# A change to a kernel

A Trainium2 kernel in raw Bass for eight cores. Each change is traced through the code before it is run; then its result is given, and at the end why.

## The inputs

From the reference program:

~~~python
kernel_name = 'mk_prb_d1_jaxref_1024_c98eac'
def setup_inputs(seed: int = 0):
    np.random.seed(seed)
    _w = jnp.asarray
    def _L0_attn_setup():
        import jax, jax.numpy as jnp
        import numpy as np
        DIM = 1024
        HEADS = 16
        DIM_HEAD = 64
        INNER = HEADS * DIM_HEAD
        SEQ = 4096
        BATCH = 1
        key = jax.random.key(seed)
        ks = jax.random.split(key, 6)
        s = 0.02
        return {'x': jax.random.normal(ks[0], (BATCH, SEQ, DIM), dtype=jnp.float32), 'Wq': jax.random.normal(ks[1], (DIM, INNER), dtype=jnp.float32) * s, 'Wk': jax.random.normal(ks[2], (DIM, INNER), dtype=jnp.float32) * s, 'Wv': jax.random.normal(ks[3], (DIM, INNER), dtype=jnp.float32) * s, 'Wo': jax.random.normal(ks[4], (INNER, DIM), dtype=jnp.float32) * s, 'bo': jax.random.normal(ks[5], (DIM,), dtype=jnp.float32) * s}
    _L0_attn_in = _L0_attn_setup()
    def _L0_ffn_setup():
        import jax, jax.numpy as jnp
        import numpy as np
        D_MODEL = 1024
        FFN = 1024
        N_EXPERTS = 8
        N_SHARED = 1
        TOP_K = 2
        B, S = (2, 2048)
        def _swiglu(h):
            a, b = jnp.split(h, 2, axis=-1)
            return jax.nn.silu(a) * b
        key = jax.random.key(seed)
        ks = jax.random.split(key, 12)
        sc = 0.02
        return {'x': jax.random.normal(ks[0], (B, S, D_MODEL), dtype=jnp.float32), 'gate_w': jax.random.normal(ks[1], (D_MODEL, N_EXPERTS), dtype=jnp.float32) * sc, 'gate_b': jnp.zeros((N_EXPERTS,), dtype=jnp.float32), 'sw1': jax.random.normal(ks[2], (N_SHARED, D_MODEL, 2 * FFN), dtype=jnp.float32) * sc, 'sb1': jnp.zeros((N_SHARED, 2 * FFN), dtype=jnp.float32), 'sw2': jax.random.normal(ks[3], (N_SHARED, FFN, D_MODEL), dtype=jnp.float32) * sc, 'sb2': jnp.zeros((N_SHARED, D_MODEL), dtype=jnp.float32), 'rw1': jax.random.normal(ks[4], (N_EXPERTS, D_MODEL, 2 * FFN), dtype=jnp.float32) * sc, 'rb1': jnp.zeros((N_EXPERTS, 2 * FFN), dtype=jnp.float32), 'rw2': jax.random.normal(ks[5], (N_EXPERTS, FFN, D_MODEL), dtype=jnp.float32) * sc, 'rb2': jnp.zeros((N_EXPERTS, D_MODEL), dtype=jnp.float32)}
    _L0_ffn_in = _L0_ffn_setup()
    _d = {
        "L0_attn_x": _L0_attn_in["x"],
        "L0_attn_Wq": _L0_attn_in["Wq"],
        "L0_attn_Wk": _L0_attn_in["Wk"],
        "L0_attn_Wv": _L0_attn_in["Wv"],
        "L0_attn_Wo": _L0_attn_in["Wo"],
        "L0_attn_bo": _L0_attn_in["bo"],
        "L0_ffn_gate_w": _L0_ffn_in["gate_w"],
        "L0_ffn_gate_b": _L0_ffn_in["gate_b"],
        "L0_ffn_sw1": _L0_ffn_in["sw1"],
        "L0_ffn_sb1": _L0_ffn_in["sb1"],
        "L0_ffn_sw2": _L0_ffn_in["sw2"],
        "L0_ffn_sb2": _L0_ffn_in["sb2"],
        "L0_ffn_rw1": _L0_ffn_in["rw1"],
        "L0_ffn_rb1": _L0_ffn_in["rb1"],
        "L0_ffn_rw2": _L0_ffn_in["rw2"],
        "L0_ffn_rb2": _L0_ffn_in["rb2"],
    }
    _x0 = _d["L0_attn_x"]
    _d["L0_attn_x"] = jax.random.normal(jax.random.fold_in(jax.random.key(seed), 1), (32, 2048, 1024), dtype=_x0.dtype)
    del _x0
    return _d
~~~

## The kernel

This version passes the check below. Parts that the changes do not touch are left out, as marked.

~~~python
from contextlib import ExitStack
import numpy as np
import ml_dtypes
import concourse.bass as bass
import concourse.mybir as mybir
from concourse.bass_utils import run_bass_kernel_spmd
import concourse.bass_utils as _bu
if not getattr(_bu, "_ldw_patched", False):
    _orig_run_command = _bu.run_command
    def _run_command_ldw(argv, **kw):
        argv = ["--enable-ldw-opt=true" if a == "--enable-ldw-opt=false" else a
                for a in argv]
        return _orig_run_command(argv, **kw)
    _bu.run_command = _run_command_ldw
    _bu._ldw_patched = True
F32 = mybir.dt.float32
BF16 = mybir.dt.bfloat16
I32 = mybir.dt.int32
AF = mybir.ActivationFunctionType
ALU = mybir.AluOpType
AX = mybir.AxisListType
N_CORES = 8
SEQ = 2048
D = 1024
NSEQ = 4
NT = SEQ // 128
EPS = 1e-5
BETA = 0.125
TOK = NSEQ * SEQ
BLK = 256
GRP = BLK // 128
HELD = 3
NBLK = 2 * TOK // BLK + 7
NQ = NBLK * BLK // 128
SPARE = 512
class Sig:
    def __init__(self, nc, ctx, name, table):
        self.sem = ctx.enter_context(nc.semaphore(name))
        self.n = 0
        self.table = table.setdefault(name, {})
    def mark(self, key, by=1):
        self.n += by
        self.table[key] = self.n
        return by
    def at(self, key):
        return self.table.get(key, 1)
def build_once(counts):
    n_seq = NSEQ
    nc = bass.Bass("TRN2", target_bir_lowering=False)
    x = nc.dram_tensor("x", [n_seq, SEQ, D], F32, kind="ExternalInput").ap()
    out = nc.dram_tensor("out", [TOK + SPARE, D], F32, kind="ExternalOutput").ap()
    wq = nc.dram_tensor("wq_pre", [8, 128, 8, 128], F32, kind="ExternalInput").ap()
    wk = nc.dram_tensor("wk_pre", [8, 128, 8, 128], F32, kind="ExternalInput").ap()
    wv = nc.dram_tensor("wv", [D, D], F32, kind="ExternalInput").ap()
    wo = nc.dram_tensor("wo", [D, D], F32, kind="ExternalInput").ap()
    bo = nc.dram_tensor("bo", [1, D], F32, kind="ExternalInput").ap()
    gw = nc.dram_tensor("gw_pre", [128, 8, 8], F32, kind="ExternalInput").ap()
    gb = nc.dram_tensor("gb", [1, 8], F32, kind="ExternalInput").ap()
    w1 = nc.dram_tensor("sw1_pre", [8, 128, 8, 2, 128], F32, kind="ExternalInput").ap()
    b1 = nc.dram_tensor("sb1_pre", [128, 16], F32, kind="ExternalInput").ap()
    w2 = nc.dram_tensor("sw2_pre", [8, 128, D], F32, kind="ExternalInput").ap()
    rw1 = nc.dram_tensor("rw1_pre", [1024, 16384], F32, kind="ExternalInput").ap()
    rb1 = nc.dram_tensor("rb1_pre", [1024, 16], F32, kind="ExternalInput").ap()
    rw2 = nc.dram_tensor("rw2_pre", [1024, 8192], F32, kind="ExternalInput").ap()
    rw1c = nc.dram_tensor("rw1_bf16", [1024, 16384], BF16).ap()
    rw2c = nc.dram_tensor("rw2_bf16", [1024, 8192], BF16).ap()
    xn_d = nc.dram_tensor("xn_rows", [TOK + SPARE, D], BF16).ap()
    slot_d = nc.dram_tensor("slot_rows", [128 * NQ, 2], I32).ap()
    rb2 = nc.dram_tensor("rb2", [8, D], F32, kind="ExternalInput").ap()
    sb2 = nc.dram_tensor("sb2", [1, D], F32, kind="ExternalInput").ap()
# ... lines 71 to 88 left out
    ident_h = nc.inline_tensor(np.eye(128, dtype=np.float32), name="identf")
# ... lines 90 to 92 left out
    with ctx:
        reserve = 212800
        nc.alloc_sbuf_tensor("manual_reserve", [128, reserve], mybir.dt.uint8)
        base = 16512
        off = [0]
        def sb(name, shape, dtype):
            nbytes = int(np.prod(shape[1:])) * (2 if dtype == BF16 else 4)
            o = (off[0] + 63) // 64 * 64
            t = nc.alloc_sbuf_tensor_at(name, shape, dtype, offset=base + o)
            off[0] = o + nbytes
            return t
        identf = sb("identf_sb", [128, 128], F32)
# ... lines 105 to 129 left out
        cw = sb("cw", [128, NT, 8], F32)
        cwT = sb("cwT", [10, SEQ], BF16)
# ... lines 132 to 138 left out
        AVT = sb("AVT", [128, 8, SEQ], BF16)
# ... lines 140 to 156 left out
        QT = sb("QT", [128, 2, SEQ], BF16)
        KT = sb("KT", [128, 2, SEQ], BF16)
# ... lines 159 to 209 left out
        pA = nc.alloc_psum_tensor("pA", [128, 2048], F32)
        pB = nc.alloc_psum_tensor("pB", [128, 2048], F32)
        def bank(i):
            return (pA if i < 4 else pB)[:, (i % 4) * 512:(i % 4) * 512 + 512]
        def pair(i):
            return (pA if i < 2 else pB)[:, (i % 2) * 1024:(i % 2) * 1024 + 1024]
        def sig(name):
            return Sig(nc, ctx, name, counts)
# ... lines 218 to 234 left out
        wq_in = [sig(f"wq_in{i}") for i in range(2)]
        wk_in = [sig(f"wk_in{i}") for i in range(2)]
# ... lines 237 to 249 left out
        cwT_ps = sig("cwT_ps")
# ... lines 251 to 259 left out
        v_sb = sig("v_sb")
# ... lines 261 to 271 left out
        top_dve = sig("top_dve")
# ... lines 273 to 275 left out
        cwT_done = sig("cwT_done")
        qk_sb = sig("qk_sb")
# ... lines 278 to 284 left out
        ry_sb = sig("ry_sb")
        slots = [(b, c) for b in range(4) for c in range(4 * b + 4)]
        block_end = [2 * (b + 1) * (b + 2) - 1 for b in range(4)]
        def skipped(i):
            b, c = slots[i]
            return max(0, c - 4 * b) * 128
        def diagonal(i):
            b, c = slots[i]
            return c >= 4 * b
        def back(hp, i, n):
            if i >= n:
                return hp, i - n
            return (hp - 1, i - n + 40) if hp > 0 else None
        def qk(k):
            return k % 2 == 0, slice((k // 2) * 512, (k // 2) * 512 + 512)
        def sync_prog(e):
            e.dma_start(out=identf[:, :], in_=ident_h.ap()).then_inc(first_in.sem, first_in.mark(0, 16))
            e.dma_start(out=gw_sb[:, :, :], in_=gw).then_inc(first_in.sem, first_in.mark("all", 16))
            def load_x(s, g):
                for i in range(4):
                    t, k = 4 * g + i, (g % 2) * 4 + i
                    e.dma_start(out=xr[:, k, :], in_=x[s, t * 128:(t + 1) * 128, :]).then_inc(
                        x_in[k].sem, x_in[k].mark((s, g), 16))
            def load_xo(s, t):
                k = t % 4
                e.dma_start(out=xo[:, k, :], in_=x[s, t * 128:(t + 1) * 128, :]).then_inc(
                    xo_in[k].sem, xo_in[k].mark((s, t), 16))
            load_x(0, 0)
            load_x(0, 1)
            e.dma_start(out=identb[:, :], in_=ident_bh.ap()).then_inc(const_in.sem, const_in.mark(1, 16))
            e.dma_start(out=below_sb[:, :], in_=below_h.ap()).then_inc(const_in.sem, const_in.mark(2, 16))
            e.dma_start(out=every_sb[:, :], in_=every_h.ap()).then_inc(const_in.sem, const_in.mark(3, 16))
            e.dma_start(out=tab_sb[:, :], in_=tab_h.ap()).then_inc(const_in.sem, const_in.mark(4, 16))
            e.dma_start(out=trimask[:, :], in_=tri_h.ap()).then_inc(const_in.sem, const_in.mark(5, 16))
            e.dma_start(out=gb_sb[:, :], in_=gb.rearrange("o e -> e o")).then_inc(const_in.sem, const_in.mark(9, 16))
            e.dma_start(out=payi[:, :, :, :], in_=token_h.ap().rearrange("p (a b c) -> p a b c", a=64, b=2)).then_inc(
                const_in.sem, const_in.mark(10, 16))
            e.dma_start(out=biasT[:, :], in_=b1).then_inc(const_in.sem, const_in.mark("all", 16))
            e.dma_start(out=slot_d, in_=spare_h.ap()).then_inc(spare_in.sem, spare_in.mark(0, 16))
            e.dma_start(out=xn_d[TOK:TOK + SPARE, :], in_=zero_h.ap()).then_inc(spare_in.sem, spare_in.mark("all", 16))
            for s in range(n_seq):
                if s > 0:
                    for k in range(4):
                        e.wait_ge(out_done[k].sem, out_done[k].at((s - 1, 12 + k)))
                    load_x(s, 1)
                for g in (2, 3):
                    e.wait_ge(xT_ps.sem, xT_ps.at((s, g - 2, 7)))
                    for i in range(4):
                        k = (g % 2) * 4 + i
                        e.wait_ge(xn_out[k].sem, xn_out[k].at((s, g - 2)))
                    load_x(s, g)
                e.wait_ge(s_done.sem, s_done.at((s, 7, 39)))
                if s + 1 < n_seq:
                    load_x(s + 1, 0)
                e.wait_ge(av_done.sem, av_done.at((s, 7, 39)))
                for t in range(4):
                    load_xo(s, t)
                for t in range(NT):
                    row = s * SEQ + t * 128
                    e.wait_ge(acc_y.sem, acc_y.at((s, t)))
                    e.dma_start(out=out[row:row + 128, :], in_=xo[:, t % 4, :]).then_inc(
                        out_done[t % 4].sem, out_done[t % 4].mark((s, t), 16))
                    if 2 <= t < NT - 2:
                        e.wait_ge(out_done[(t - 2) % 4].sem, out_done[(t - 2) % 4].at((s, t - 2)))
                        load_xo(s, t + 2)
        def pool_prog(e):
# ... lines 351 to 353 left out
            def load_qk(s, n):
                i = n % 2
                e.dma_start(out=wqb[:, i, :, :], in_=wq[n, :, :, :]).then_inc(wq_in[i].sem, wq_in[i].mark((s, n), 16))
                e.dma_start(out=wkb[:, i, :, :], in_=wk[n, :, :, :]).then_inc(wk_in[i].sem, wk_in[i].mark((s, n), 16))
            def load_w1(s, pr):
                i = pr % 2
                e.dma_start(out=w1b[:, i, :, :, :], in_=w1[pr, :, :, :, :]).then_inc(
                    w1_in[i].sem, w1_in[i].mark((s, pr), 16))
            def scatter(t):
                for k in range(2):
                    e.indirect_dma_start(
                        out=slot_d, out_offset=bass.IndirectOffsetOnAxis(ap=pos_i[:, k, t:t + 1], axis=0),
                        in_=payi[:, t, k, :], in_offset=None).then_inc(slot_out.sem, slot_out.mark((t, k), 16))
            mask = trimask[:, :]
            mask = bass.AP(mask.tensor, mask.offset, [list(mask.ap[0]), [0, 2], list(mask.ap[1])])
            def weights(s, hp):
                if hp == 0:
                    e.wait_ge(xnT_done.sem, xnT_done.at((s, 3, 7)))
                    e.wait_ge(gate_mm.sem, gate_mm.at((s, 3, 7)))
                    e.dma_start(out=wo_sb[:, :, :], in_=wo.rearrange("(c p) d -> p c d", p=128)).then_inc(
                        wo_in.sem, wo_in.mark(s, 16))
                if hp < 6:
                    e.wait_ge(p_done.sem, p_done.at((s, hp, 7)))
                    load_qk(s, hp + 2)
                elif hp == 7:
                    e.wait_ge(p_done.sem, p_done.at((s, 7, 7)))
                    load_w1(s, 0)
                    load_w1(s, 1)
                r0 = (s * 8 + hp) * 32
                e.dma_start(out=rw1c[r0:r0 + 32, :].rearrange("p (a b) -> p a b", b=2048),
                            in_=rw1[r0:r0 + 32, :].rearrange("p (a b) -> p a b", b=2048)).then_inc(
                    conv_in.sem, conv_in.mark((s, hp, 0), 16))
                e.dma_start(out=rw2c[r0:r0 + 32, :].rearrange("p (a b) -> p a b", b=2048),
                            in_=rw2[r0:r0 + 32, :].rearrange("p (a b) -> p a b", b=2048)).then_inc(
                    conv_in.sem, conv_in.mark((s, hp, 1), 16))
            for s in range(n_seq):
# ... lines 390 to 396 left out
                for g in range(4):
# ... lines 398 to 403 left out
                    if g == 0:
                        if s > 0:
                            e.wait_ge(y_done.sem, y_done.at((s - 1, NT - 1)))
                        e.memset(V_sb[:, :, :, 1, :], 1.0).then_inc(ones_set.sem, ones_set.mark(s))
                if s == 0:
                    e.wait_ge(const_in.sem, const_in.at("all"))
                for hp in range(8):
                    for i in range(40):
                        if diagonal(i):
                            o = skipped(i)
                            eb = expT[:, (40 * hp + i) % 8, :, o:o + 128]
                            e.wait_ge(exp_done.sem, exp_done.at((s, hp, i)))
                            e.tensor_tensor(eb, eb, mask, op=ALU.mult).then_inc(
                                mask_done.sem, mask_done.mark((s, hp, i)))
                        if i == 12:
                            weights(s, hp)
                        if last and (hp, i) == (2, 35):
                            e.wait_ge(spare_in.sem, spare_in.at("all"))
                            e.wait_ge(pay_done.sem, pay_done.at((s, 1)))
                            e.wait_ge(rank_dve.sem, rank_dve.at("pos"))
                        if last and hp > 2 and i in (13, 15, 17, 25, 27, 29, 31, 33):
                            scatter(8 * (hp - 3) + (i - 13) // 2 - (0 if i < 20 else 3))
                e.wait_ge(av_done.sem, av_done.at((s, 7, 39)))
                e.dma_start(out=w2b[:, :, :], in_=w2.rearrange("c p d -> p c d")).then_inc(
# ... lines 428 to 439 left out
            def load_w1(j):
                i = j % HELD
                e.indirect_dma_start(
                    out=rw1_sb[:, i, :], out_offset=None, in_=rw1c,
                    in_offset=bass.IndirectOffsetOnAxis(ap=wrow[:, j:j + 1], axis=0),
                    bounds_check=last_row, oob_is_err=False).then_inc(rw1_in[i].sem, rw1_in[i].mark((j, 0), 16))
                e.indirect_dma_start(
                    out=rb1_sb[:, i, :], out_offset=None, in_=rb1,
                    in_offset=bass.IndirectOffsetOnAxis(ap=wrow[:, j:j + 1], axis=0),
                    bounds_check=last_row, oob_is_err=False).then_inc(rw1_in[i].sem, rw1_in[i].mark(j, 16))
            def load_w2(j):
                i = j % HELD
                e.indirect_dma_start(
                    out=rw2_sb[i][:, :], out_offset=None, in_=rw2c,
                    in_offset=bass.IndirectOffsetOnAxis(ap=wrow[:, j:j + 1], axis=0),
                    bounds_check=last_row, oob_is_err=False).then_inc(rw2_in[i].sem, rw2_in[i].mark(j, 16))
            def load_x(j):
                i = j % 2
                for g in range(GRP):
                    e.indirect_dma_start(
                        out=xg[:, i, g, :], out_offset=None, in_=xn_d,
                        in_offset=bass.IndirectOffsetOnAxis(ap=sloti[:, GRP * j + g, 0:1], axis=0)).then_inc(
                        xg_in[i].sem, xg_in[i].mark((j, g), 16))
            def add_y(j):
                if j > 0:
                    e.wait_ge(ry_out.sem, 16 * GRP * j)
                for g in range(GRP):
                    e.wait_ge(ry_sb.sem, ry_sb.at((j, g)))
                    e.indirect_dma_start(
                        out=out, out_offset=bass.IndirectOffsetOnAxis(ap=sloti[:, GRP * j + g, 0:1], axis=0),
                        in_=ry[j % 2][:, g, :], in_offset=None, compute_op=ALU.add).then_inc(ry_out.sem, ry_out.mark((j, g), 16))
# ... lines 471 to 476 left out
            load_x(1)
            e.wait_ge(y_done.sem, y_done.at((n_seq - 1, NT - 1)))
            for j in range(1, HELD):
                load_w1(j)
# ... lines 481 to 501 left out
        def pe_prog(e):
            e.wait_ge(first_in.sem, first_in.at("all"))
            for s in range(n_seq):
                def turn_x(g, kc):
                    m = g * 8 + kc
                    if kc == 0:
                        e.wait_ge(xn_done.sem, xn_done.at((s, 4 * g + 3)))
                    if m >= 3:
                        e.wait_ge(xnf_done.sem, xnf_done.at((s, (m - 3) // 8, (m - 3) % 8)))
                    elif s > 0:
                        e.wait_ge(acc_y.sem, acc_y.at((s - 1, 12 + m // 2)))
                    for i in range(4):
                        mm = e.transpose(bank(m % 3)[:, i * 128:(i + 1) * 128],
                                         xr[:, (g % 2) * 4 + i, kc * 128:(kc + 1) * 128], identf[:, :])
                    mm.then_inc(xT_ps.sem, xT_ps.mark((s, g, kc)))
                def gate(g, kc):
                    e.wait_ge(xnf_done.sem, xnf_done.at((s, g, kc)))
                    if kc == 0 and g > 0:
                        e.wait_ge(glog_done.sem, glog_done.at((s, g - 1)))
                    e.matmul(bank(3)[0:8, :], gw_sb[:, kc, :], xnTf[:, kc, :], start=(kc == 0), stop=(kc == 7),
                             skip_group_check=True).then_inc(gate_mm.sem, gate_mm.mark((s, g, kc)))
                def turn_gate(g):
                    e.wait_ge(gsb_done.sem, gsb_done.at((s, g)))
                    for i in range(4):
                        mm = e.transpose(bank(3)[:, i * 8:i * 8 + 8], gsb[:, i * 128:(i + 1) * 128], identf[0:8, 0:8])
                    mm.then_inc(glT_ps.sem, glT_ps.mark((s, g)))
                def values(g, i):
                    t = 4 * g + i
                    if t == 0:
                        e.wait_ge(wv_in.sem, wv_in.at(s))
                    if t >= 2:
                        e.wait_ge(v_sb.sem, v_sb.at((s, t - 2)))
                    elif s > 0:
                        e.wait_ge(acc_y.sem, acc_y.at((s - 1, 14 + t)))
                    e.wait_ge(xnT_done.sem, xnT_done.at((s, g, 7)))
                    for kc in range(8):
                        for nb in range(2):
                            mm = e.matmul(pair(2 + t % 2)[:, nb * 512:(nb + 1) * 512],
                                          xnT[:, kc, t * 128:(t + 1) * 128],
                                          wv_sb[:, kc, nb * 512:(nb + 1) * 512],
                                          start=(kc == 0), stop=(kc == 7))
                    mm.then_inc(v_done.sem, v_done.mark((s, t)))
                for g in range(5):
                    for i in range(4):
# ... lines 546 to 555 left out
                        if g < 4 and i > 0:
                            gate(g, 2 * i)
                            gate(g, 2 * i + 1)
                def project(hp, k, kcs, to):
                    queries, tokens = qk(k)
                    w = wqb if queries else wkb
                    for kc in kcs:
                        mm = e.matmul(to, w[:, hp % 2, kc, :], xnT[:, kc, tokens], start=(kc == 0), stop=(kc == 7),
                                      skip_group_check=True)
                    if kcs[-1] == 7:
                        mm.then_inc(p_done.sem, p_done.mark((s, hp, k)))
                e.wait_ge(wq_in[0].sem, wq_in[0].at((s, 0)))
                e.wait_ge(wk_in[0].sem, wk_in[0].at((s, 0)))
                e.wait_ge(xnf_done.sem, xnf_done.at((s, 3, 7)))
                for k in range(8):
                    if k >= 3:
                        e.wait_ge(qk_sb.sem, qk_sb.at((s, 0, k - 3)))
                    project(0, k, range(8), bank(k % 3))
                def score(hp, i):
                    b, c = slots[i]
                    o = skipped(i)
                    sc = pair(i % 2)
                    if back(hp, i, 2) is not None:
                        e.wait_ge(exp_done.sem, exp_done.at((s,) + back(hp, i, 2)))
                    e.matmul(sc[:, o:512], KT[0:64, hp % 2, c * 128:(c + 1) * 128],
                             QT[0:64, hp % 2, b * 512 + o:(b + 1) * 512], start=True, stop=True, skip_group_check=True)
                    e.matmul(sc[:, 512 + o:1024], KT[64:128, hp % 2, c * 128:(c + 1) * 128],
                             QT[64:128, hp % 2, b * 512 + o:(b + 1) * 512], start=True, stop=True,
                             skip_group_check=True).then_inc(s_done.sem, s_done.mark((s, hp, i)))
                def av(hp, i):
                    b, c = slots[i]
                    o = skipped(i)
                    if c >= 4 * b:
                        e.wait_ge(mask_done.sem, mask_done.at((s, hp, i)))
                    else:
                        e.wait_ge(exp_done.sem, exp_done.at((s, hp, i)))
                    for hh in range(2):
                        u = 2 * (4 * hp + b) + hh
                        if c == 0 and u >= 3:
                            n, h = divmod(u - 3, 2)
                            e.wait_ge(avc_done.sem, avc_done.at((s, n // 4, n % 4, h)))
                        mm = e.matmul(bank(4 + u % 3)[:, o:512],
                                      V_sb[:, c, hp, hh:hh + 2, :].rearrange("p a d -> p (a d)"),
                                      expT[:, (40 * hp + i) % 8, hh, o:512], start=(c == 0), stop=(c == 4 * b + 3),
                                      skip_group_check=True)
                    mm.then_inc(av_done.sem, av_done.mark((s, hp, i)))
                e.wait_ge(v_sb.sem, v_sb.at((s, NT - 1)))
                e.wait_ge(glog_done.sem, glog_done.at((s, 3)))
                e.wait_ge(qk_sb.sem, qk_sb.at((s, 0, 7)))
                e.wait_ge(ones_set.sem, ones_set.at(s))
                for hp in range(8):
                    if hp < 7:
                        e.wait_ge(wq_in[(hp + 1) % 2].sem, wq_in[(hp + 1) % 2].at((s, hp + 1)))
                        e.wait_ge(wk_in[(hp + 1) % 2].sem, wk_in[(hp + 1) % 2].at((s, hp + 1)))
                    if hp > 0:
                        e.wait_ge(qk_sb.sem, qk_sb.at((s, hp, 7)))
                    for i in range(40):
                        score(hp, i)
                        ago = back(hp, i, 2)
                        if ago is not None:
                            if slots[ago[1]][1] == 1:
                                av(ago[0], ago[1] - 1)
                            if slots[ago[1]][1] > 0:
                                av(*ago)
                        if hp < 7 and i % 5 < 3:
                            k, r = divmod(i, 5)
                            if r == 0 and k > 0:
                                e.wait_ge(qk_sb.sem, qk_sb.at((s, hp + 1, k - 1)))
                            if s == n_seq - 1 and (hp, i) == (1, 20):
                                e.wait_ge(rank_dve.sem, rank_dve.at("within"))
                            if s == n_seq - 1 and (hp, i) == (1, 25):
                                e.wait_ge(rank_dve.sem, rank_dve.at("copied"))
                            project(hp + 1, k, range(3 * r, min(3 * r + 3, 8)), bank(7))
                        if s == n_seq - 1 and (hp, i) == (1, 19):
                            e.wait_ge(member_done.sem, member_done.at(0))
                            e.wait_ge(qk_sb.sem, qk_sb.at((s, 2, 3)))
                            e.matmul(bank(7), below_sb[:, :], member[:, :], start=True, stop=True,
                                     skip_group_check=True).then_inc(rank_ps.sem, rank_ps.mark("within"))
                        if s == n_seq - 1 and (hp, i) == (1, 24):
                            e.wait_ge(qk_sb.sem, qk_sb.at((s, 2, 4)))
                            e.matmul(bank(7), every_sb[:, :], member[:, :], start=True, stop=True,
                                     skip_group_check=True).then_inc(rank_ps.sem, rank_ps.mark("every"))
                av(7, 38)
                av(7, 39)
                for pr in range(8):
                    i = pr % 2
                    e.wait_ge(w1_in[i].sem, w1_in[i].at((s, pr)))
                    if pr > 0:
                        e.wait_ge(silu_done.sem, silu_done.at((s, pr - 1)))
                    else:
                        e.wait_ge(exp_done.sem, exp_done.at((s, 7, 39)))
                    for kc in range(8):
                        for nb in range(4):
                            mm = e.matmul(pA[:, nb * 512:(nb + 1) * 512], w1b[:, i, kc, 0, :],
                                          xnT[:, kc, nb * 512:(nb + 1) * 512], start=(kc == 0), stop=(kc == 7))
                    mm.then_inc(a_done.sem, a_done.mark((s, pr)))
                    if pr > 0:
                        e.wait_ge(g_done.sem, g_done.at((s, pr - 1)))
                    else:
                        e.wait_ge(avc_done.sem, avc_done.at((s, 7, 3, 1)))
                        e.wait_ge(top_dve.sem, top_dve.at((s, "cw")))
                        for t in range(NT):
                            mm = e.transpose(pB[0:8, t * 128:(t + 1) * 128], cw[:, t, :], identf[:, :])
                        mm.then_inc(cwT_ps.sem, cwT_ps.mark(s))
                        e.wait_ge(cwT_done.sem, cwT_done.at(s))
                    for kc in range(8):
                        for nb in range(4):
                            mm = e.matmul(pB[:, nb * 512:(nb + 1) * 512], w1b[:, i, kc, 1, :],
                                          xnT[:, kc, nb * 512:(nb + 1) * 512], start=(kc == 0), stop=(kc == 7))
                    mm.then_inc(b_done.sem, b_done.mark((s, pr)))
                e.wait_ge(silu_done.sem, silu_done.at((s, 7)))
                e.wait_ge(wo_in.sem, wo_in.at(s))
                e.wait_ge(avT_done.sem, avT_done.at((s, 7, 3)))
                e.wait_ge(bias_in.sem, bias_in.at("all"))
                for t in range(NT):
                    wp = pair(t % 4)
                    if t == 2:
# ... lines 673 to 688 left out
                    for nb in range(2):
                        mm = e.matmul(wp[:, nb * 512:(nb + 1) * 512], cwT[0:10, t * 128:(t + 1) * 128],
                                      rows_sb[0:10, nb * 512:(nb + 1) * 512], start=False, stop=True,
                                      skip_group_check=True)
                    mm.then_inc(y_done.sem, y_done.mark((s, t)))
            e.wait_ge(acc_y.sem, acc_y.at((n_seq - 1, NT - 1)))
            def turn(j):
                e.wait_ge(xg_in[j % 2].sem, xg_in[j % 2].at((j, GRP - 1)))
                for k in range(2):
# ... lines 698 to 702 left out
                    for i in range(4):
                        for g in range(GRP):
                            mm = e.transpose(to[:, i * BLK + g * 128:i * BLK + (g + 1) * 128],
                                             xg[:, j % 2, g, (4 * k + i) * 128:(4 * k + i + 1) * 128], identb[:, :])
                    mm.then_inc(xgT_ps.sem, xgT_ps.mark((j, k)))
            turn(0)
            for j in range(NBLK):
# ... lines 710 to 712 left out
                for pr in range(8):
# ... lines 714 to 717 left out
                    for kc in range(8):
                        c0 = kc * 2048 + pr * 128
                        mm = e.matmul(pA[:, ao:ao + BLK], rw1_sb[:, h, c0:c0 + 128], xgT[:, i, kc, :],
                                      start=(kc == 0), stop=(kc == 7))
                    mm.then_inc(ra_done.sem, ra_done.mark((j, pr)))
                    if n >= 2:
                        e.wait_ge(rg_done.sem, n - 1)
                    for kc in range(8):
                        c0 = kc * 2048 + 1024 + pr * 128
                        mm = e.matmul(pA[:, 1024 + ao:1024 + ao + BLK], rw1_sb[:, h, c0:c0 + 128], xgT[:, i, kc, :],
                                      start=(kc == 0), stop=(kc == 7))
                    mm.then_inc(rb_mm.sem, rb_mm.mark((j, pr)))
                if j + 1 < NBLK:
                    turn(j + 1)
                e.wait_ge(rw2_in[h].sem, rw2_in[h].at(j))
                e.wait_ge(rg_done.sem, rg_done.at((j, 7)))
                for g in range(GRP):
                    if j > 0:
                        e.wait_ge(ry_sb.sem, ry_sb.at((j - 1, g)))
                    for fc in range(8):
                        for nb in range(2):
                            mm = e.matmul(pair(2 + g)[:, nb * 512:(nb + 1) * 512],
                                          rgT[:, i, fc, g * 128:(g + 1) * 128],
                                          rw2_sb[h][:, fc * 1024 + nb * 512:fc * 1024 + (nb + 1) * 512],
                                          start=(fc == 0), stop=(fc == 7))
                    mm.then_inc(ry_done.sem, ry_done.mark((j, g)))
        def act_prog(e):
            def scale(s, g):
                e.wait_ge(stat_done.sem, stat_done.at((s, 4 * g + 3)))
                e.activation(lnv[:, :], mv[:, 4 * g:4 * g + 4, 1], AF.Ln, bias=epsc[:, :]).then_inc(
                    ln_done.sem, ln_done.mark((s, g)))
                e.wait_ge(ln_done.sem, ln_done.at((s, g)))
                e.activation(rstd[:, 4 * g:4 * g + 4], lnv[:, :], AF.Exp, scale=-0.5).then_inc(
                    rstd_done.sem, rstd_done.mark((s, g)))
# ... lines 752 to 815 left out
        def bc16(ap2d):
            return bass.AP(ap2d.tensor, ap2d.offset, [list(d) for d in ap2d.ap] + [[0, 8]])
        def ranks(e):
            def step(key):
                return rank_dve.sem, rank_dve.mark(key)
            def steady():
                e.wait_ge(rank_dve.sem, rank_dve.n)
# ... lines 823 to 835 left out
            def over_last(ap, n):
                return bass.AP(ap.tensor, ap.offset, [list(d) for d in ap.ap] + [[0, n]])
            def over_first(ap, n):
                d = [list(x) for x in ap.ap]
                return bass.AP(ap.tensor, ap.offset, [d[0], [0, n]] + d[1:])
            f1v = first[:, :, :].rearrange("p t x -> p x t")
            f2v = second[:, :, :].rearrange("p t x -> p x t")
            e.wait_ge(rank_ps.sem, rank_ps.at("within"))
            e.tensor_copy(rank[:, 2, :], bank(7)).then_inc(*step("within"))
            yield
            e.wait_ge(rank_ps.sem, rank_ps.at("every"))
            e.tensor_copy(rank[:, 0, :], bank(7)).then_inc(*step("copied"))
            yield
            steady()
# ... lines 850 to 892 left out
            steady()
            e.tensor_scalar(block_e, block_e, 7.0, 128.0, op0=ALU.min, op1=ALU.mult).then_inc(*step("w2"))
            steady()
            e.tensor_tensor(same[:, HELD:NBLK], block_e[:, HELD:NBLK], block_e[:, 0:NBLK - HELD],
# ... lines 897 to 903 left out
        def dve_prog(e):
# ... lines 905 to 908 left out
            e.memset(epsc[:, :], EPS).then_inc(dve_set.sem, dve_set.mark("eps"))
            e.memset(cwT[:, :], 1.0).then_inc(dve_set.sem, dve_set.mark("cwT"))
            def stats(s, t):
                g, i = divmod(t, 4)
                k = (g % 2) * 4 + i
                e.wait_ge(x_in[k].sem, x_in[k].at((s, g)))
                e.bn_stats(bn[:, i, 0, :], xr[:, k, 0:512]).then_inc(bn_done.sem, bn_done.mark((s, t, 0)))
                e.bn_stats(bn[:, i, 1, :], xr[:, k, 512:1024]).then_inc(bn_done.sem, bn_done.mark((s, t, 1)))
                e.wait_ge(bn_done.sem, bn_done.n)
                e.bn_aggr(mv[:, t, :], bn[:, i, :, :]).then_inc(stat_done.sem, stat_done.mark((s, t)))
            def normed(s, t):
                g, i = divmod(t, 4)
                k = (g % 2) * 4 + i
                e.wait_ge(rstd_done.sem, rstd_done.at((s, g)))
                e.tensor_scalar(xr[:, k, :], xr[:, k, :], mv[:, t, 0:1], rstd[:, t:t + 1],
                                op0=ALU.subtract, op1=ALU.mult).then_inc(xn_done.sem, xn_done.mark((s, t)))
# ... lines 925 to 928 left out
            for s in range(n_seq):
                def logits(g):
                    e.wait_ge(glT_ps.sem, glT_ps.at((s, g)))
                    e.tensor_copy(glog[:, 4 * g:4 * g + 4, :],
                                  bank(3)[:, 0:32].rearrange("p (a x) -> p a x", a=4)).then_inc(
                        glog_done.sem, glog_done.mark((s, g)))
                for g in range(4):
                    for kc in range(8):
# ... lines 937 to 939 left out
                        if g > 0:
                            e.wait_ge(gate_mm.sem, gate_mm.at((s, g - 1, kc)))
                            e.wait_ge(xnT_done.sem, xnT_done.at((s, g - 1, kc)))
                        e.tensor_copy(xnTf[:, kc, :], bank((g * 8 + kc) % 3)).then_inc(
                            xnf_done.sem, xnf_done.mark((s, g, kc)))
                        if g < 3:
# ... lines 946 to 959 left out
                    if (s, g) == (0, 0):
                        e.wait_ge(const_in.sem, const_in.at("all"))
                    e.tensor_scalar(gsb[:, :], bank(3)[0:8, :], gb_sb[:, :], None, op0=ALU.add).then_inc(
                        gsb_done.sem, gsb_done.mark((s, g)))
                logits(3)
                def evacuate(hp, k, frm):
                    queries, tokens = qk(k)
                    e.wait_ge(p_done.sem, p_done.at((s, hp, k)))
                    if queries:
                        e.tensor_scalar(QT[:, hp % 2, tokens], frm, BETA, None, op0=ALU.mult).then_inc(
                            qk_sb.sem, qk_sb.mark((s, hp, k)))
                    else:
                        e.tensor_copy(KT[:, hp % 2, tokens], frm).then_inc(qk_sb.sem, qk_sb.mark((s, hp, k)))
                for k in range(4):
                    e.wait_ge(xn_out[k].sem, xn_out[k].at((s, 2)))
                for k in range(8):
                    evacuate(0, k, bank(k % 3))
                g3 = glog[:, :, :]
                e.wait_ge(glog_done.sem, glog_done.n)
                e.reduce_max(mx3, g3, axis=AX.X, negate=True).then_inc(top_dve.sem, top_dve.mark((s, "max")))
                e.wait_ge(top_dve.sem, top_dve.n)
                e.tensor_tensor(probs, g3, bc16(mxa), op=ALU.add).then_inc(top_dve.sem, top_dve.mark((s, "shift")))
                def first_of_max(srcv, fdst, w):
# ... lines 983 to 1003 left out
                def choose():
# ... lines 1005 to 1011 left out
                    e.wait_ge(top_dve.sem, top_dve.n)
                    e.tensor_copy(first[:, s * NT:(s + 1) * NT, :], f1).then_inc(top_dve.sem, top_dve.mark((s, "f1")))
                    if s == 0:
                        e.wait_ge(const_in.sem, const_in.at("all"))
                    e.tensor_copy(payf[:, s * NT:(s + 1) * NT, 0, 1], mxa).then_inc(pay_done.sem, pay_done.mark((s, 0)))
                    yield
                    e.tensor_scalar(c1, f1, -2.0, None, op0=ALU.mult).then_inc(top_dve.sem, top_dve.mark((s, "m0")))
# ... lines 1019 to 1022 left out
                    e.wait_ge(top_dve.sem, top_dve.n)
                    e.tensor_copy(second[:, s * NT:(s + 1) * NT, :], c2).then_inc(top_dve.sem, top_dve.mark((s, "f2")))
                    e.tensor_copy(payf[:, s * NT:(s + 1) * NT, 1, 1], mxa).then_inc(pay_done.sem, pay_done.mark((s, 1)))
                    e.tensor_tensor(f1, f1, c2, op=ALU.add).then_inc(top_dve.sem, top_dve.mark((s, "both")))
                    e.wait_ge(top_dve.sem, top_dve.n)
                    e.tensor_tensor(cw[:, :, :], probs, f1, op=ALU.mult).then_inc(top_dve.sem, top_dve.mark((s, "cw")))
                    yield
                choice = choose()
                ranking = ranks(e)
                def norm(hp, b, part):
                    n = 4 * hp + b
                    bank0, bank1 = bank(4 + 2 * n % 3), bank(4 + (2 * n + 1) % 3)
                    if part == 0:
                        e.wait_ge(av_done.sem, av_done.at((s, hp, block_end[b])))
                        if avT_done.n:
                            e.wait_ge(avT_done.sem, avT_done.n)
                        e.transpose(sums[0:64, :], bank0[64:128, :]).then_inc(norm_dve.sem, norm_dve.mark((s, n, "t0")))
                        e.tensor_copy(avS[0:64, :], bank0[0:64, :]).then_inc(avc_done.sem, avc_done.mark((s, hp, b, 0)))
                    elif part == 1:
                        e.transpose(sums[64:128, :], bank1[0:64, :]).then_inc(
                            norm_dve.sem, norm_dve.mark((s, n, "t1")))
                        e.tensor_copy(avS[64:128, :], bank1[64:128, :]).then_inc(
                            avc_done.sem, avc_done.mark((s, hp, b, 1)))
                    else:
                        e.wait_ge(norm_dve.sem, norm_dve.n)
                        e.reciprocal(r16[:, :], sums[:, :].rearrange("p (i c) -> p i c", c=32)[:, :, 0]).then_inc(
                            norm_dve.sem, norm_dve.mark((s, n, "r")))
                        e.wait_ge(norm_dve.sem, norm_dve.n)
                        spread = bass.AP(r16[:, :].tensor, r16[:, :].offset, [list(d) for d in r16[:, :].ap] + [[0, 32]])
                        e.transpose(rcp[:, :].rearrange("p (i c) -> p i c", c=32), spread).then_inc(
                            norm_dve.sem, norm_dve.mark((s, n, "tr")))
                        e.wait_ge(norm_dve.sem, norm_dve.n)
                        e.wait_ge(avc_done.sem, avc_done.n)
                        e.tensor_tensor(AVT[:, hp, b * 512:(b + 1) * 512], avS[:, :], rcp[:, :], op=ALU.mult).then_inc(
                            avT_done.sem, avT_done.mark((s, hp, b)))
                for hp in range(8):
                    for i in range(40):
                        if hp < 7 and i % 5 == 3:
                            evacuate(hp + 1, i // 5, bank(7))
                        for part in range(3):
                            ago = back(hp, i, 2 + part)
                            if ago is not None and ago[1] in block_end:
                                norm(ago[0], block_end.index(ago[1]), part)
                        if hp == 0 and i in (19, 29):
                            next(choice)
                        if s == n_seq - 1 and (hp, i) == (0, 34):
                            e.wait_ge(top_dve.sem, top_dve.at((n_seq - 1, "f2")))
                            e.tensor_tensor(member[:, :].rearrange("p (x t) -> p x t", t=64), first[:, :, :].rearrange("p t x -> p x t"),
                                            second[:, :, :].rearrange("p t x -> p x t"), op=ALU.add).then_inc(
                                member_done.sem, member_done.mark(0))
                        if s == n_seq - 1 and (hp, i) in ((1, 19), (1, 24), (1, 29), (1, 34), (2, 19), (2, 29)):
                            next(ranking)
                for part in range(3):
                    norm(7, 3, part)
                e.wait_ge(cwT_ps.sem, cwT_ps.at(s))
                e.tensor_copy(cwT[0:8, :], pB[0:8, :]).then_inc(cwT_done.sem, cwT_done.mark(s))
                for pr in range(8):
                    e.wait_ge(b_done.sem, b_done.at((s, pr)))
                    e.wait_ge(silu_done.sem, silu_done.at((s, pr)))
                    e.scalar_tensor_tensor(gT[:, pr, :], pB[:, 0:2048], biasT[:, pr + 8:pr + 9],
                                           sa[:, :], op0=ALU.add, op1=ALU.mult).then_inc(
                        g_done.sem, g_done.mark((s, pr)))
                    if pr == 3 and s + 1 < n_seq:
                        for t in range(4):
                            stats(s + 1, t)
# ... lines 1088 to 1095 left out
            def turned(j):
                for k in range(2):
                    e.wait_ge(xgT_ps.sem, xgT_ps.at((j, k)))
                    if j > 1 and k == 0:
                        e.wait_ge(rb_mm.sem, rb_mm.at((j - 2, 7)))
                    e.tensor_copy(xgT[:, j % 2, 4 * k:4 * k + 4, :],
                                  pA[:, k * 1024:k * 1024 + 512].bitcast(BF16).rearrange("p (a b) -> p a b", b=BLK)).then_inc(
                        xgT_done.sem, xgT_done.mark((j, k)))
# ... lines 1104 to 1124 left out
def build_program():
    counts = {}
    build_once(counts)
    return build_once(counts)
_PROG_CACHE = {}
def _get_prog(n_seq=NSEQ):
    if n_seq not in _PROG_CACHE:
        _PROG_CACHE[n_seq] = build_program()
    return _PROG_CACHE[n_seq]
# ... lines 1134 to 1171 left out
def kernel(**inputs):
    x = np.ascontiguousarray(inputs["L0_attn_x"], np.float32)
    w = _prep_weights(inputs)
    nc = _get_prog(NSEQ)
    in_maps = []
    for c in range(N_CORES):
        m = dict(w)
        m["x"] = np.ascontiguousarray(x[c * NSEQ:(c + 1) * NSEQ])
        in_maps.append(m)
    res = run_bass_kernel_spmd(nc, in_maps, core_ids=list(range(N_CORES)))
    outs = [res.results[c]["out"][:TOK].reshape(NSEQ, SEQ, D) for c in range(N_CORES)]
    return np.concatenate(outs, axis=0)
~~~

## The check

Each version is built for the chip and then run in the instruction-level simulator with its race detector on. The run must end, and the outputs must be finite and agree with the reference within bounds. A version can fail by a data race, a semaphore race, a deadlock, NaN or inf, wrong values, a read of memory that it has not written, or a refusal by the build. The simulator fills memory that was never written with NaN and refuses most reads of bytes that still belong to an earlier tile. The race detector takes semaphore waits and drains, with what follows from them, as order. Queue order serves between TensorE's matmuls and transposes, except in the row-tile case below; on another engine it does not order a compute instruction's write after an earlier compute instruction's read, whatever the distance. It also counts as data races, when nothing orders them, two engines on one PSUM bank and 32-partition quadrant, reads included; two matmuls from different row tiles of one tiling mode into one bank and quadrant; and two Pool instructions in which different Q7 cores both read or both write the same 16 partitions, the cores being counted from each operand's start partition. A wait on an engine's compute instruction covers its earlier compute instructions. Most reads of SBUF or PSUM bytes last written under another tensor's name are refused, padding included.

## Change 1, to the kernel above

~~~diff
--- before.py
+++ after.py
@@ -295,6 +295,8 @@
             if i >= n:
                 return hp, i - n
             return (hp - 1, i - n + 40) if hp > 0 else None
+        def due(hp, i):
+            return divmod(8 * hp + 4 + i // 5, 8)
         def qk(k):
             return k % 2 == 0, slice((k // 2) * 512, (k // 2) * 512 + 512)
         def sync_prog(e):
@@ -415,7 +417,7 @@
                             e.wait_ge(exp_done.sem, exp_done.at((s, hp, i)))
                             e.tensor_tensor(eb, eb, mask, op=ALU.mult).then_inc(
                                 mask_done.sem, mask_done.mark((s, hp, i)))
-                        if i == 12:
+                        if i == 24:
                             weights(s, hp)
                         if last and (hp, i) == (2, 35):
                             e.wait_ge(spare_in.sem, spare_in.at("all"))
@@ -567,7 +569,7 @@
                 e.wait_ge(wq_in[0].sem, wq_in[0].at((s, 0)))
                 e.wait_ge(wk_in[0].sem, wk_in[0].at((s, 0)))
                 e.wait_ge(xnf_done.sem, xnf_done.at((s, 3, 7)))
-                for k in range(8):
+                for k in range(4):
                     if k >= 3:
                         e.wait_ge(qk_sb.sem, qk_sb.at((s, 0, k - 3)))
                     project(0, k, range(8), bank(k % 3))
@@ -601,15 +603,11 @@
                     mm.then_inc(av_done.sem, av_done.mark((s, hp, i)))
                 e.wait_ge(v_sb.sem, v_sb.at((s, NT - 1)))
                 e.wait_ge(glog_done.sem, glog_done.at((s, 3)))
-                e.wait_ge(qk_sb.sem, qk_sb.at((s, 0, 7)))
                 e.wait_ge(ones_set.sem, ones_set.at(s))
                 for hp in range(8):
-                    if hp < 7:
-                        e.wait_ge(wq_in[(hp + 1) % 2].sem, wq_in[(hp + 1) % 2].at((s, hp + 1)))
-                        e.wait_ge(wk_in[(hp + 1) % 2].sem, wk_in[(hp + 1) % 2].at((s, hp + 1)))
-                    if hp > 0:
-                        e.wait_ge(qk_sb.sem, qk_sb.at((s, hp, 7)))
                     for i in range(40):
+                        if slots[i][1] == 0:
+                            e.wait_ge(qk_sb.sem, qk_sb.at((s, hp, 2 * slots[i][0] + 1)))
                         score(hp, i)
                         ago = back(hp, i, 2)
                         if ago is not None:
@@ -617,22 +615,36 @@
                                 av(ago[0], ago[1] - 1)
                             if slots[ago[1]][1] > 0:
                                 av(*ago)
-                        if hp < 7 and i % 5 < 3:
-                            k, r = divmod(i, 5)
-                            if r == 0 and k > 0:
-                                e.wait_ge(qk_sb.sem, qk_sb.at((s, hp + 1, k - 1)))
+                        ph, k = due(hp, i)
+                        if ph < 8 and i % 5 < 3:
+                            r = i % 5
+                            if r == 0:
+                                e.wait_ge(qk_sb.sem, qk_sb.at((s, ph, k - 1) if k else (s, ph - 1, 7)))
+                                if k == 0:
+                                    e.wait_ge(wq_in[ph % 2].sem, wq_in[ph % 2].at((s, ph)))
+                                    e.wait_ge(wk_in[ph % 2].sem, wk_in[ph % 2].at((s, ph)))
                             if s == n_seq - 1 and (hp, i) == (1, 20):
                                 e.wait_ge(rank_dve.sem, rank_dve.at("within"))
                             if s == n_seq - 1 and (hp, i) == (1, 25):
                                 e.wait_ge(rank_dve.sem, rank_dve.at("copied"))
-                            project(hp + 1, k, range(3 * r, min(3 * r + 3, 8)), bank(7))
+                            project(ph, k, range(3 * r, min(3 * r + 3, 8)), bank(7))
+                        if hp == 7 and i in (29, 31, 33, 35):
+                            q = (i - 29) // 2
+                            e.wait_ge(top_dve.sem, top_dve.at((s, "cw")))
+                            if q > 0:
+                                e.wait_ge(cwT_done.sem, cwT_done.at((s, q - 1)))
+                            else:
+                                e.wait_ge(qk_sb.sem, qk_sb.at((s, 7, 7)))
+                            for t in range(4 * q, 4 * q + 4):
+                                mm = e.transpose(bank(7)[0:8, (t % 4) * 128:(t % 4 + 1) * 128], cw[:, t, :], identf[:, :])
+                            mm.then_inc(cwT_ps.sem, cwT_ps.mark((s, q)))
                         if s == n_seq - 1 and (hp, i) == (1, 19):
                             e.wait_ge(member_done.sem, member_done.at(0))
-                            e.wait_ge(qk_sb.sem, qk_sb.at((s, 2, 3)))
+                            e.wait_ge(qk_sb.sem, qk_sb.at((s, 1, 7)))
                             e.matmul(bank(7), below_sb[:, :], member[:, :], start=True, stop=True,
                                      skip_group_check=True).then_inc(rank_ps.sem, rank_ps.mark("within"))
                         if s == n_seq - 1 and (hp, i) == (1, 24):
-                            e.wait_ge(qk_sb.sem, qk_sb.at((s, 2, 4)))
+                            e.wait_ge(qk_sb.sem, qk_sb.at((s, 2, 0)))
                             e.matmul(bank(7), every_sb[:, :], member[:, :], start=True, stop=True,
                                      skip_group_check=True).then_inc(rank_ps.sem, rank_ps.mark("every"))
                 av(7, 38)
@@ -653,11 +665,7 @@
                         e.wait_ge(g_done.sem, g_done.at((s, pr - 1)))
                     else:
                         e.wait_ge(avc_done.sem, avc_done.at((s, 7, 3, 1)))
-                        e.wait_ge(top_dve.sem, top_dve.at((s, "cw")))
-                        for t in range(NT):
-                            mm = e.transpose(pB[0:8, t * 128:(t + 1) * 128], cw[:, t, :], identf[:, :])
-                        mm.then_inc(cwT_ps.sem, cwT_ps.mark(s))
-                        e.wait_ge(cwT_done.sem, cwT_done.at(s))
+                        e.wait_ge(cwT_done.sem, cwT_done.at((s, 3)))
                     for kc in range(8):
                         for nb in range(4):
                             mm = e.matmul(pB[:, nb * 512:(nb + 1) * 512], w1b[:, i, kc, 1, :],
@@ -972,7 +980,7 @@
                         e.tensor_copy(KT[:, hp % 2, tokens], frm).then_inc(qk_sb.sem, qk_sb.mark((s, hp, k)))
                 for k in range(4):
                     e.wait_ge(xn_out[k].sem, xn_out[k].at((s, 2)))
-                for k in range(8):
+                for k in range(4):
                     evacuate(0, k, bank(k % 3))
                 g3 = glog[:, :, :]
                 e.wait_ge(glog_done.sem, glog_done.n)
@@ -1057,12 +1065,17 @@
                             avT_done.sem, avT_done.mark((s, hp, b)))
                 for hp in range(8):
                     for i in range(40):
-                        if hp < 7 and i % 5 == 3:
-                            evacuate(hp + 1, i // 5, bank(7))
+                        if i % 5 == 3 and due(hp, i)[0] < 8:
+                            evacuate(*due(hp, i), bank(7))
                         for part in range(3):
                             ago = back(hp, i, 2 + part)
                             if ago is not None and ago[1] in block_end:
                                 norm(ago[0], block_end.index(ago[1]), part)
+                        if hp == 7 and i in (30, 32, 34, 36):
+                            q = (i - 30) // 2
+                            e.wait_ge(cwT_ps.sem, cwT_ps.at((s, q)))
+                            e.tensor_copy(cwT[0:8, q * 512:(q + 1) * 512], bank(7)[0:8, :]).then_inc(
+                                cwT_done.sem, cwT_done.mark((s, q)))
                         if hp == 0 and i in (19, 29):
                             next(choice)
                         if s == n_seq - 1 and (hp, i) == (0, 34):
@@ -1074,8 +1087,6 @@
                             next(ranking)
                 for part in range(3):
                     norm(7, 3, part)
-                e.wait_ge(cwT_ps.sem, cwT_ps.at(s))
-                e.tensor_copy(cwT[0:8, :], pB[0:8, :]).then_inc(cwT_done.sem, cwT_done.mark(s))
                 for pr in range(8):
                     e.wait_ge(b_done.sem, b_done.at((s, pr)))
                     e.wait_ge(silu_done.sem, silu_done.at((s, pr)))
~~~

### Trace

1. The hunks in diff order.
- `due(hp, i)` is new: it maps a slot to the pair (head pair, piece k) projected there.
- Pool: `weights(s, hp)` moves from slot 12 to slot 24.
- PE prologue: `range(8)` becomes `range(4)`, on banks 0, 1, 2, 0.
- PE: the wait on `qk_sb` (0,7) goes, and so do the per-head waits on `wq_in`, `wk_in` and `qk_sb` (hp,7). A wait on `qk_sb` (hp, 2b+1) is added where c is 0.
- PE: in-loop projection follows `due`, on bank 7, with the `wq_in`/`wk_in` waits at k = 0.
- PE: the `cw` transposes move to head pair 7, slots 29, 31, 33, 35, on bank 7, with `cwT_ps` keyed (s, q).
- PE: the rank matmuls wait on (1,7) and (2,0). The pB transposes before the second half of w1 go, and a wait on `cwT_done` (s,3) remains.
- DVE: the prologue evacuates four pieces, the loop evacuates by `due`, and `cwT` is copied in four parts at slots 30, 32, 34, 36.

2. `due`: 8·hp + 4 + i//5, divided by 8. For hp = 0, slots 0 to 19 give (0,4) to (0,7), and slots 20 to 39 give (1,0) to (1,3). For hp = 3, slot 20 gives (4,0). For hp = 7, slots 0 to 19 give (7,4) to (7,7), and later slots give 8, which `ph < 8` excludes. With prologue pieces (0,0) to (0,3), every piece is made once. DVE evacuates at i % 5 == 3, after the PE's third part at i % 5 == 2, so the two lists match.

3. Do scores have their Q and K in time? Blocks begin at i = 0, 4, 12, 24, and wait for k = 1, 3, 5, 7. Piece 5 is projected at slots 5 to 7 and evacuated at DVE slot 8, before PE slot 12. Piece 7 is projected at 15 to 17 and evacuated at 18, before 24. Even pieces are queries and odd ones keys; all are marked in order by DVE instructions on one semaphore, so the wait for 2b+1 covers piece 2b and every earlier one. The operands of scores are covered.

4. Do the PSUM banks of the prologue survive? PE runs
`project(0, k, range(8), bank(k % 3))` for k = 0, 1, 2, 3, so the banks are 0, 1, 2, 0. Only k = 3 waits, for `qk_sb` (s,0,0). DVE then runs `evacuate(0, k, bank(k % 3))`: (0,2) reads bank 2 and (0,3) reads bank 0.
After the prologue PE waits for `v_sb` (s,15), `glog_done` (s,3), `ones_set` and, at slot 0, `qk_sb.at((s, hp, 2 * slots[i][0] + 1))`, which is `qk_sb` (s,0,1). Then `score(0, 0)`: `sc = pair(0)` is pA columns 0 to 1023, banks 0 and 1, and o = 0. `back(0, 0, 2)` is None, so there is no wait on `exp_done`. The first matmul writes `sc[:, 0:512]`, the whole of bank 0, with `start=True`.

5. Question: does anything order `evacuate(0, 3, bank(0))` before that matmul? The wait for (0,1) covers the evacuations of k = 0 and 1 only. The next `qk_sb` wait is `e.wait_ge(qk_sb.sem, qk_sb.at((s, ph, k - 1) if k else (s, ph - 1, 7)))` with (ph, k) = (0,4), that is (0,3), and it stands after `score(0, i)` in the body of slot 0. It is too late for slot 0.
`glog_done` (s,3) is marked in `logits(3)`, which DVE issues before its evacuations. `ones_set` comes from Pool after `y_done` of the last sequence.
`v_sb` (s,15) is marked in lines left out, but it concerns V from `values`, whose matmuls precede the projections on PE. Nothing printed makes it follow the evacuation of piece 3. The removed `e.wait_ge(qk_sb.sem, qk_sb.at((s, 0, 7)))` covered that evacuation.

6. Are these two really close in time? PE issues `project(0,3)`, whose completion raises `p_done` (0,3), and goes straight to `score(0,0)`. DVE's read of bank 0 can begin only after that `p_done`. So the read of bank 0 by DVE and the write by PE, on the same quadrants (the reads span 128 partitions), run together. The Trainium skill's PSUM page says that a TensorE write and a VectorE read on one bank and quadrant at once raise a collision, and that hardware does not arbitrate. The score's `start=True` also overwrites piece 3, the keys of tokens 512 to 1023.

7. `score(0,1)` at slot 1 writes `pair(1)`, banks 2 and 3. By then the slot-0 wait for (0,3) has passed, before `project(0,4)`, so `evacuate(0,2)` from bank 2 is done. Only slot 0 is unordered, and the same code runs for each of the four sequences.

8. Pool's `weights` at slot 24 waits for `p_done` (s,hp,7), raised at slot 17 of the same head pair. `load_qk(s, hp+2)` then overwrites half hp % 2 after its last use; its first use is at hp+1, slot 20. Pool's masks 20 to 23 come before it, so no cycle with PE appears. For hp = 7 the wait is likewise met at slot 17.

9. Rank matmuls: at (1,19) the wait for (1,7) is met by DVE slot 18, so bank 7 is free. At (1,20) PE waits for "within", copied by DVE at (1,19). At (1,24) the wait for (2,0) is met by DVE slot 23. At (1,25) PE waits for "copied". Bank 7 is handed over each time.

10. `cwT`: `cw` is made in `choose`, advanced at hp 0, slots 19 and 29 (its body is partly left out). Transposes put 8 partitions in bank 7, columns 0 to 511, after `qk_sb` (7,7) for q = 0 and after `cwT_done` (s, q-1) later. DVE copies at the next slot. Norm reads banks 4 to 6 only. The write of `cwT` comes after PE work that follows the last sequence's reads, through `cwT_ps`. The wait for `cwT_done` (s,3) frees bank 7 for the w1 matmuls. Whether lines 673 to 688 use the old key is not shown.

11. Bank 7 for `project(0,4)`: `values` used `pair(3)`, banks 6 and 7, and PE has waited for `v_sb` (s,15). It closes.

12. Weighing: the new projections, `cwT` and rank hand-overs hold. The conflict of step 5 is met first, in sequence 0 at slot 0, and the printed waits leave it open on every schedule. Wrong values would follow, but the detector should report the unordered accesses to bank 0 first. The forecast is a data race on PSUM bank 0 between `score(0, 0)` and `evacuate(0, 3, bank(0))`.

Verdict before the run: it fails with a data race (chance of passing: 4 in 100).

### Result

The version failed with a data race.

~~~text
PsumBankConflict: PSUM bank conflict (core 0): DVE READ(pA) and the earlier PE WRITE(pA) both use PSUM bank 0, partitions 0-31, and nothing orders them: the earlier instruction is PE instruction #465 and engine DVE is only synchronized with PE instructions through #464.
Prior Instruction I-684 :  PE Matmult out=[dt.float32@pA_set:[[2048, 128], [1, 512]]] in=[dt.bfloat16@QT_79_set:[[4096, 64], [1, 512]], dt.bfloat16@KT_80_set:[[4096, 64], [1, 128]]] start_tensor_calc=True stop_tensor_calc=True tile_size=(64, 128) tile_position=(0, 0) 
Current Instruction I-38145 : DVE TensorCopy out=[dt.bfloat16@KT_80_set+512:[[4096, 128], [1, 512]]] in=[dt.float32@pA_set:[[2048, 128], [1, 512]]]  update:S[qk_sb]++1
~~~

## Trying a fix

Step 5 already found this fault. Prior I-684, PE #465, is the first matmul of `score(0, 0)`; current I-38145 is `evacuate(0, 3, bank(0))`, writing KT+512, and DVE is synchronized only through PE #464. PE needs a wait for `qk_sb` (s,0,3) before its first score.

~~~diff
--- before.py
+++ after.py
@@ -604,4 +604,5 @@
                 e.wait_ge(v_sb.sem, v_sb.at((s, NT - 1)))
                 e.wait_ge(glog_done.sem, glog_done.at((s, 3)))
+                e.wait_ge(qk_sb.sem, qk_sb.at((s, 0, 3)))
                 e.wait_ge(ones_set.sem, ones_set.at(s))
                 for hp in range(8):
~~~

The wait puts all four prologue evacuations before slot 0 in every sequence, so banks 0 to 2 are free. DVE needs only `project(0, 3)` and earlier work for them, so no cycle arises, and no count changes. Bank 7 passes in turn between projections, rank matmuls and `cwT` transposes. The remaining risk is a second fault in left-out lines, such as a use of the old `cwT_done` key or memory shared with the half-pair buffers. Chance of passing: 86 in 100.

The patched version passed the check.

The run confirms the order on bank 0; the patched version was not run on a chip. The patch cures the fault: the overlap it removes, of piece 3's evacuation with `score(0, 0)` on bank 0, is the fault itself. Another bank for piece 3 might serve with suitable waits. The forecast's "DVE needs only `project(0, 3)` and earlier work" is false: DVE first waits for `xn_out` (s,2), which adds no cycle. The forecast's risk guessed at left-out lines.

## Why change 1 failed

A TensorE write and a VectorE read of one PSUM bank and quadrant must be ordered one way or the other; the check's text and the Trainium skill's PSUM page both give this rule. Here the read must come first, because the score overwrites what it reads. The removed wait for `qk_sb` (s,0,7) covered all the prologue's evacuations. On a chip, accesses that overlap raise an error and readers mostly get wrong data, and the score can overwrite unread keys; no chip run shows it.

The trace in hindsight. The forecast was right, with the right pair named. Step 5 decided it: the (0,1) wait leaves `evacuate(0, 3, bank(0))` open, and the (0,3) wait follows `score(0, 0)`.

Step 7 holds too: it closes bank 2 by that later wait, which stands ahead of `score(0, 1)`, so the patch needs nothing more for the prologue's banks.

Step 6 overstates: PE does not go straight from `project(0, 3)` to `score(0, 0)` but first passes the waits that step 4 lists, so the read and the write can run together and need not.

Step 5 rested partly on left-out `v_sb` lines, and step 10 left open lines 673 to 688. The patched version keeps every other hunk, so its pass covers the `cwT`, rank and projection hand-overs of steps 8 to 11 together in the simulator, none of them tested alone.

To carry over. When a wait on the last of several evacuations is narrowed to an earlier one, list every PSUM bank the next writer covers and check that the narrowed wait, or some other order, covers the last read of each.
